# Extra PE-busy matmuls into bank PA in the segment loop of the tensor engine program

A Trainium2 kernel in raw Bass, reviewed for correctness before it was run.

## The reference

~~~python
import numpy as np
import jax
import jax.numpy as jnp
def _softmax(x, axis=-1):
    return jax.nn.softmax(x, axis=axis)
def _gelu(x):
    return jax.nn.gelu(x, approximate=True)
def _silu(x):
    return jax.nn.silu(x)
def _sigmoid(x):
    return jax.nn.sigmoid(x)
def _layernorm(x, axis=-1, eps=1e-05):
    m = jnp.mean(x, axis=axis, keepdims=True)
    v = jnp.var(x, axis=axis, keepdims=True)
    return (x - m) / jnp.sqrt(v + eps)
def _scatter_add(tgt, idx, src, axis=0):
    return tgt.at[idx].add(src)
def _segment_sum(src, seg, n):
    return jax.ops.segment_sum(src, seg, n)
kernel_name = 'mk_seq_preln_d1_jaxref_r8_3629d3'
def setup_inputs(seed: int=0):
    np.random.seed(seed)
    _w = jnp.asarray
    def _L0_attn_setup():
        import jax, jax.numpy as jnp
        import numpy as np
        D_MODEL = 128
        D_STATE = 16
        D_CONV = 4
        EXPAND = 2
        D_INNER = D_MODEL * EXPAND
        def soft_clamp(x, lo, hi, sharp):
            c = (hi + lo) / 2.0
            r = (hi - lo) / 2.0
            return jnp.tanh((x - c) / (r + 1e-08) * sharp) / sharp * r + c
        key = jax.random.key(seed)
        ks = jax.random.split(key, 9)
        B, L = (2, 128)
        x = jax.random.normal(ks[0], (B, L, D_MODEL), jnp.float32)
        norm_w = jnp.ones((D_MODEL,), jnp.float32)
        W_in = jax.random.normal(ks[1], (2 * D_INNER, D_MODEL), jnp.float32) * 0.02
        conv_w = jax.random.normal(ks[2], (D_INNER, 1, D_CONV), jnp.float32) * 0.02
        conv_b = jnp.zeros((D_INNER,), jnp.float32)
        W_dt = jax.random.normal(ks[3], (D_INNER, D_INNER), jnp.float32) * 0.02
        b_dt = jnp.full((D_INNER,), -2.0, jnp.float32)
        W_B = jax.random.normal(ks[4], (D_STATE, D_INNER), jnp.float32) * 0.02
        W_C = jax.random.normal(ks[5], (D_STATE, D_INNER), jnp.float32) * 0.02
        A_log = jax.random.normal(ks[6], (D_INNER, D_STATE), jnp.float32) * 0.1
        D_param = jnp.full((D_INNER,), 0.1, jnp.float32)
        W_out = jax.random.normal(ks[7], (D_MODEL, D_INNER), jnp.float32) * 0.02
        residual_scale = jnp.asarray(0.3, jnp.float32)
        return dict(x=x, norm_w=norm_w, W_in=W_in, conv_w=conv_w, conv_b=conv_b, W_dt=W_dt, b_dt=b_dt, W_B=W_B, W_C=W_C, A_log=A_log, D_param=D_param, W_out=W_out, residual_scale=residual_scale)
    _L0_attn_in = _L0_attn_setup()
    def _L0_ffn_setup():
        import jax, jax.numpy as jnp
        import numpy as np
        key = jax.random.key(seed)
        k1, k2, k3, k4 = jax.random.split(key, 4)
        B, T, M = (4, 256, 128)
        E, F = (16, 512)
        x = jax.random.normal(k1, (B, T, M), dtype=jnp.float32) * 0.02
        Wg = jax.random.normal(k2, (M, E), dtype=jnp.float32) * 0.02
        w1 = jax.random.normal(k3, (E, M, F), dtype=jnp.float32) * 0.02
        w2 = jax.random.normal(k4, (E, F, M), dtype=jnp.float32) * 0.02
        return {'x': x, 'Wg': Wg, 'w1': w1, 'w2': w2}
    _L0_ffn_in = _L0_ffn_setup()
    _d = {'L0_attn_x': _L0_attn_in['x'], 'L0_attn_norm_w': _L0_attn_in['norm_w'], 'L0_attn_W_in': _L0_attn_in['W_in'], 'L0_attn_conv_w': _L0_attn_in['conv_w'], 'L0_attn_conv_b': _L0_attn_in['conv_b'], 'L0_attn_W_dt': _L0_attn_in['W_dt'], 'L0_attn_b_dt': _L0_attn_in['b_dt'], 'L0_attn_W_B': _L0_attn_in['W_B'], 'L0_attn_W_C': _L0_attn_in['W_C'], 'L0_attn_A_log': _L0_attn_in['A_log'], 'L0_attn_D_param': _L0_attn_in['D_param'], 'L0_attn_W_out': _L0_attn_in['W_out'], 'L0_attn_residual_scale': _L0_attn_in['residual_scale'], 'L0_ffn_Wg': _L0_ffn_in['Wg'], 'L0_ffn_w1': _L0_ffn_in['w1'], 'L0_ffn_w2': _L0_ffn_in['w2']}
    _x0 = _d['L0_attn_x']
    _d['L0_attn_x'] = jax.random.normal(jax.random.fold_in(jax.random.key(seed), 1), (8, 512, 128), dtype=_x0.dtype)
    del _x0
    return _d
def reference(L0_attn_x, L0_attn_norm_w, L0_attn_W_in, L0_attn_conv_w, L0_attn_conv_b, L0_attn_W_dt, L0_attn_b_dt, L0_attn_W_B, L0_attn_W_C, L0_attn_A_log, L0_attn_D_param, L0_attn_W_out, L0_attn_residual_scale, L0_ffn_Wg, L0_ffn_w1, L0_ffn_w2):
    def _L0_attn_ref(x, norm_w, W_in, conv_w, conv_b, W_dt, b_dt, W_B, W_C, A_log, D_param, W_out, residual_scale):
        import jax, jax.numpy as jnp
        import numpy as np
        D_MODEL = 128
        D_STATE = 16
        D_CONV = 4
        EXPAND = 2
        D_INNER = D_MODEL * EXPAND
        def soft_clamp(x, lo, hi, sharp):
            c = (hi + lo) / 2.0
            r = (hi - lo) / 2.0
            return jnp.tanh((x - c) / (r + 1e-08) * sharp) / sharp * r + c
        B, L, _ = x.shape
        var = jnp.mean(x * x, axis=-1, keepdims=True)
        xn = x * jax.lax.rsqrt(var + 1e-06) * norm_w
        proj = xn @ W_in.T
        x_branch, gate = (proj[..., :D_INNER], proj[..., D_INNER:])
        xc = jax.lax.conv_general_dilated(jnp.swapaxes(x_branch, 1, 2), conv_w, (1,), [(D_CONV - 1, 0)], dimension_numbers=('NCH', 'OIH', 'NCH'), feature_group_count=D_INNER)
        xc = xc + conv_b[None, :, None]
        xc = jnp.swapaxes(xc, 1, 2)
        xc = xc * jax.nn.sigmoid(xc)
        dt = soft_clamp(jax.nn.softplus(xc @ W_dt.T + b_dt), 0.001, 0.1, 0.5)
        Bp = xc @ W_B.T
        Cp = xc @ W_C.T
        A = -jnp.exp(soft_clamp(A_log, -5.0, 5.0, 0.5))
        dt_A = soft_clamp(dt[..., None] * A[None, None], -8.0, 8.0, 0.5)
        dA = jnp.exp(dt_A)
        dB = dt[..., None] * Bp[:, :, None, :]
        h0 = jnp.zeros((B, D_INNER, D_STATE), jnp.float32)
        def step(h, inp):
            dA_t, dB_t, x_t, C_t, t = inp
            h = h * dA_t + dB_t * x_t[:, :, None]
            nrm = jnp.sqrt(jnp.sum(h * h, axis=(1, 2), keepdims=True))
            fac = jnp.minimum(20.0 / (nrm + 1e-08), 1.0)
            h = jnp.where(t % 10 == 0, h * fac, h)
            y = jnp.einsum('bdn,bn->bd', h, C_t) + D_param * x_t
            return (h, y)
        xs = (jnp.swapaxes(dA, 0, 1), jnp.swapaxes(dB, 0, 1), jnp.swapaxes(xc, 0, 1), jnp.swapaxes(Cp, 0, 1), jnp.arange(L))
        _, ys = jax.lax.scan(step, h0, xs)
        x_ssm = jnp.swapaxes(ys, 0, 1)
        x_out = x_ssm * (gate * jax.nn.sigmoid(gate)) @ W_out.T
        scale = jax.nn.sigmoid(residual_scale) * 0.5
        return x + scale * x_out
    def _L0_ffn_ref(x, Wg, w1, w2):
        import jax, jax.numpy as jnp
        import numpy as np
        d = x.shape[-1]
        xr = x.reshape(-1, d)
        S = xr.shape[0]
        E = Wg.shape[1]
        C = (S + E - 1) // E
        gate = jax.nn.softmax(xr @ Wg, axis=-1)
        idx = jnp.argmax(gate, axis=1)
        gates_s = jnp.take_along_axis(gate, idx[:, None], axis=1)[:, 0]
        onehot = jax.nn.one_hot(idx, E, dtype=jnp.int32)
        loc = jnp.sum((jnp.cumsum(onehot, axis=0) - 1) * onehot, axis=1)
        valid = loc < C
        loc_pad = jnp.minimum(loc, C)
        dispatched = jnp.zeros((E, C + 1, d), dtype=x.dtype).at[idx, loc_pad].set(xr)
        dispatched = dispatched[:, :C]
        h = jax.nn.relu(jnp.einsum('ecm,emf->ecf', dispatched, w1))
        expert_out = jnp.einsum('ecf,efm->ecm', h, w2)
        gathered = expert_out[idx, jnp.minimum(loc, C - 1)]
        combined = gathered * (gates_s * valid.astype(x.dtype))[:, None]
        return combined.reshape(x.shape)
    x = L0_attn_x
    x = x + _L0_attn_ref(_layernorm(x, axis=-1), L0_attn_norm_w, L0_attn_W_in, L0_attn_conv_w, L0_attn_conv_b, L0_attn_W_dt, L0_attn_b_dt, L0_attn_W_B, L0_attn_W_C, L0_attn_A_log, L0_attn_D_param, L0_attn_W_out, L0_attn_residual_scale)
    x = x + _L0_ffn_ref(_layernorm(x, axis=-1), L0_ffn_Wg, L0_ffn_w1, L0_ffn_w2)
    return x
_drawn_inputs = setup_inputs
def setup_inputs(seed=0):
    import zlib
    import numpy as np
    out = dict(_drawn_inputs(seed))
    spreads = {'L0_attn_norm_w': (1.0, 0.6),
     'L0_attn_conv_b': (0.0, 0.8),
     'L0_attn_b_dt': (-2.0, 0.6),
     'L0_attn_D_param': (0.10000000149011612, 0.6)}
    factors = {'L0_attn_W_in': 8.0,
     'L0_attn_conv_w': 8.0,
     'L0_attn_W_dt': 8.0,
     'L0_attn_W_B': 8.0,
     'L0_attn_W_C': 8.0,
     'L0_attn_A_log': 8.0,
     'L0_attn_W_out': 8.0,
     'L0_ffn_Wg': 8.0,
     'L0_ffn_w1': 8.0,
     'L0_ffn_w2': 8.0}
    for name, (base, spread) in spreads.items():
        noise = np.random.default_rng([zlib.crc32(name.encode()), seed]).standard_normal(out[name].shape)
        drawn = base * np.exp(spread * noise) if base else spread * noise
        out[name] = jnp.asarray(drawn.astype(out[name].dtype))
    for name, factor in factors.items():
        out[name] = (out[name] * factor).astype(out[name].dtype)
    return out
~~~

## The kernel before

This version passed the check below.

Parts that the change does not touch are left out, as marked.

~~~python
from contextlib import ExitStack
import concourse.bass as bass
from concourse import mybir
ALU = mybir.AluOpType
ACT = mybir.ActivationFunctionType
AX_X = mybir.AxisListType.X
F32 = mybir.dt.float32
BF16 = mybir.dt.bfloat16
I32 = mybir.dt.int32
P = 128
SEG = 10
SLOT = SEG + 1
SPW = 6
HALF = 3
WIN = SPW * SEG
COLS = WIN + 1
TAPS = 4
GRID = WIN + TAPS
RING = 3
LNK = 11
NO_TOKEN = 65536.0
MAX_NORM = 20.0
E_MAX = 2.0 ** 57
# ... lines 24 to 27 left out
def mamba_moe(nc, x, norm_w, W_in, conv_w, conv_b, W_dt, b_dt, W_B, W_C, A_log, D_param, W_out,
              residual_scale, Wg, w1, w2, out):
    B, T, DM = x.shape
    DI, NST = A_log.shape
    E, _, F = w1.shape
    H = DI // P
    RH = NST * B
    ROWS = H * RH
    NSEG = (T + SEG - 1) // SEG
    NWIN = (NSEG + SPW - 1) // SPW
    TILES = B * GRID // P
    TOK = B * T
    NT = TOK // P
    CAP = (TOK + E - 1) // E
    FC = F // P
    CT = CAP // P
    assert DM == P and TILES * P == 512 and CAP == 256 and NWIN == 9 and B * SEG * H == 160
    BS = B * SEG
    GRAN = [(0, 82), (82, 128), (128, 210), (210, ROWS)]
    NG = len(GRAN)
    SQROW = 208
    CP0 = 12
    CGRP = [(0, 6), (6, 12)]
    NP = NST - CP0
    with ExitStack() as ctx:
        def sb(name, shape, dt=F32):
            return ctx.enter_context(nc.sbuf_tensor(name, shape, dt))
        def sem(name):
            return ctx.enter_context(nc.semaphore(name))
        def dram(name, shape):
            return nc.dram_tensor(name, shape, F32, kind="Internal").ap()
        xpad = dram("xpad", (TOK + GRID, DM))
        b_d = dram("b_d", (NWIN, SPW, NST, BS))
        c_d = dram("c_d", (NWIN, SPW, NP, BS))
        cdg_d = dram("cdg_d", (2, SPW, CP0, CP0, BS))
        b0_d = dram("b0_d", (NST, B))
        xx_d = dram("xx_d", (NWIN, P, TILES * DM))
# ... lines 65 to 68 left out
        bound_w = sb("bound_w", [P, 1])
        ones_w = sb("ones_w", [P, P])
        wT = sb("wT", [P, 18, P])
        conv_c = sb("conv_c", [P, H, TAPS])
# ... lines 73 to 94 left out
        h = sb("h", [P, RING, ROWS * SLOT])
        scr = sb("scr", [P, RING * (NST + NP) * BS])
        bb = scr[:, 0:RING * NST * BS].rearrange("p (r c) -> p r c", r=RING)
        cc4 = scr[:, RING * NST * BS:].rearrange("p (r c) -> p r c", r=RING)
        sqb = sb("sqb", [P, ROWS])
        s_p = sb("s_p", [P, B])
# ... lines 101 to 123 left out
        b0b = sb("b0b", [P, NST, B])
        cs = sb("cs", [NST, SPW * BS])
        cdg = sb("cdg", [P, 2, CP0 * BS])
        yg = sb("yg", [P, 2, H, B, GRID])
        h2b = sb("h2b", [P, TILES, DM])
        h2T = sb("h2T", [P, TILES, P])
        lgb = sb("lgb", [P, TILES, E])
        ps = ctx.enter_context(nc.psum_tensor("ps", [P, 8, 512], F32))
        CBANK = (3, 4)
        YB, PA, PB = 5, 6, 7
        FCOL = H * BS
        NCOL = FCOL + B
# ... lines 136 to 161 left out
        xT_done = sem("xT_done"); xnT_ready = sem("xnT_ready")
        xh_done = sem("xh_done"); g_done = sem("g_done"); x_read = sem("x_read"); tg_done = sem("tg_done")
        xc_ready = sem("xc_ready"); sg_made = sem("sg_made")
        dt_done = sem("dt_done"); bc_done = sem("bc_done"); dt_read = sem("dt_read"); e_capped = sem("e_capped")
# ... lines 166 to 174 left out
        y_done = sem("y_done"); yg_done = sem("yg_done"); pre_done = sem("pre_done")
        op_done = sem("op_done"); x1_done = sem("x1_done"); st2_done = sem("st2_done")
        rstd2_done = sem("rstd2_done"); h2_ready = sem("h2_ready"); h2T_done = sem("h2T_done")
        h2T_ready = sem("h2T_ready"); lg_done = sem("lg_done"); lg_ready = sem("lg_ready")
        stat_step = sem("stat_step"); stat2_step = sem("stat2_step")
        N_WLOAD = 11
        LAST_SEGS = NSEG - SPW * (NWIN - 1)
        LS = NSEG - 1
# ... lines 183 to 186 left out
        NS = E * CT
# ... lines 188 to 196 left out
        WR = 4
# ... lines 198 to 243 left out
        PRE, SLOTS, GATES = 0, 6, 7
# ... lines 245 to 256 left out
        LOCH = 4
# ... lines 258 to 414 left out
        def pe_tail(pe):
            pe.wait_ge(tot_ready, 1)
            pe.matmul(ps[:, PRE, 0:E], tri[:], tot, start=True, stop=True).then_inc(pre_mm, 1)
            pe.wait_ge(hi_ready, 2)
            pe.wait_ge(places_in, 1)
# ... lines 420 to 437 left out
            def up(e, k, loads):
# ... lines 439 to 441 left out
                for c in range(FC):
# ... lines 443 to 446 left out
                    ins = pe.matmul(ps[:, 2 + 2 * q + c // 2, (c % 2) * CAP:(c % 2 + 1) * CAP],
                                    w1s[:, k, c * P:(c + 1) * P], xTs[:, q, :], start=True, stop=True)
                    if c % 2:
                        ins.then_inc(up_done, 1)
# ... lines 451 to 461 left out
            for _ in range(10):
                pe.matmul(ps[:, PRE, 0:P], ident[:], ident[:], start=True, stop=True)
            turn(0, 0, 1)
            up(0, 0, 1)
# ... lines 466 to 485 left out
        def _(sp):
# ... lines 487 to 496 left out
            sp.dma_start(z[:, 16 * P:18 * P], W_out).then_inc(ld_w, 16)
            sp.dma_start(cbh[:], conv_b.rearrange("(k p) -> p k", p=P), allow_slow_non_contiguous=True).then_inc(ld_w, 16)
            sp.dma_start(bdt[:], b_dt.rearrange("(k p) -> p k", p=P), allow_slow_non_contiguous=True).then_inc(ld_w, 16)
            sp.dma_start(dpar[:], D_param.rearrange("(k p) -> p k", p=P), allow_slow_non_contiguous=True).then_inc(ld_w, 16)
            sp.dma_start(asc[:], A_log.rearrange("(k p) n -> p k n", p=P)).then_inc(ld_w, 16)
            sp.dma_start(nw[:], norm_w.rearrange("(p o) -> p o", o=1)).then_inc(ld_w, 16)
# ... lines 503 to 513 left out
            sp.dma_start(cdg_d.rearrange("q s k n c -> (q s k n c)").rearrange("(p c) -> p c", p=P),
                         cdg[:].rearrange("p q c -> p (q c)")[:, 0:2 * SPW * CP0 * CP0 * BS // P]).then_inc(st_cz, 16)
            def store_xx(v):
                sp.wait_ge(xx_made, v + 1)
                sp.dma_start(xx_d[v], xx[:].rearrange("p i m -> p (i m)")).then_inc(st_xx, 16)
            def store_bc(v):
# ... lines 520 to 523 left out
                sp.dma_start(c_d[v].rearrange("s n c -> n s c"),
                             cs[CP0:NST, :].rearrange("p (s c) -> p s c", c=BS)).then_inc(st_c, 16)
                at_least(sp, cb_done, 2 * SPW * (v - 1))
                if v == 0:
                    sp.wait_ge(st_cz, 16)
                d = cdg_d[v % 2]
                d = bass.AP(tensor=d.tensor, offset=d.offset,
                            ap=[[(CP0 + 1) * BS, CP0], [CP0 * CP0 * BS, SPW], [1, BS]])
                sp.dma_start(d, cs[0:CP0, :].rearrange("p (s c) -> p s c", c=BS)).then_inc(st_cd, 16)
            def spread_b(S):
                w, s = place_of(S)
                at_least(sp, bm_done, 4 * (S - RING + 1))
                sp.wait_ge(st_b, 16 * (w + 1))
                sp.dma_start(bb[:, S % RING, :], b_d[w, s].rearrange("(o n) c -> o (n c)", o=1)
                             .to_broadcast([P, NST * BS])).then_inc(ld_bb[S % RING], 16)
            def load_cd(S):
                w, s = place_of(S)
                at_least(sp, cb_done, 2 * (S - 1))
                sp.wait_ge(st_cd, 16 * (w + 1))
                sp.dma_start(cdg[0:CP0, S % 2, :],
                             cdg_d[w % 2, s].rearrange("k n c -> k (n c)")).then_inc(ld_cd[S % 2], 16)
            def spread_cp(S):
# ... lines 546 to 548 left out
                sp.dma_start(cc4[:, S % RING, :], c_d[w, s].rearrange("(o n) c -> o (n c)", o=1)
                             .to_broadcast([P, NP * BS])).then_inc(ld_cc[S % RING], 16)
            def load_x(v):
                sp.wait_ge(xx_made, v)
# ... lines 553 to 620 left out
        def _(pool):
# ... lines 622 to 662 left out
            def products(S):
# ... lines 664 to 670 left out
                for hf in range(H):
                    us = cols(u[:, w % 2], hf)[:, :, SEG * s + 1:SEG * s + 1 + SEG]
                    for n0 in (0, nn):
                        o = hr[:, hf * RH + n0 * B:hf * RH + (n0 + nn) * B, 1:SLOT]
                        pool.tensor_tensor(
                            o.rearrange("p (n b) t -> p n b t", b=B),
                            us.unsqueeze(1).to_broadcast([P, nn, B, SEG]),
                            bb[:, S % RING, n0 * BS:(n0 + nn) * BS].rearrange("p (n b t) -> p n b t", b=B, t=SEG),
                            ALU.mult).then_inc(bm_done, 1)
            def c_last(S):
                pool.wait_ge(ld_cc[S % RING], 16 * (S // RING + 1))
                pool.wait_ge(gscan, NG * (S + 1))
                m = rows(h, S % RING).rearrange("p (f r) t -> p f r t", f=H)[:, :, CP0 * B:NST * B, 0:SEG]
                pool.tensor_tensor(m, m, cc4[:, S % RING, :].rearrange("p (r t) -> p r t", t=SEG)
                                   .unsqueeze(1).to_broadcast([P, H, NP * B, SEG]), ALU.mult).then_inc(cp_step, 1)
# ... lines 686 to 756 left out
        def _(act):
# ... lines 758 to 766 left out
            def evac_xT(v):
                act.wait_ge(xT_done, v + 1)
                at_least(act, g_done, 2 * v)
                act.copy(xnT[:].rearrange("p b t -> p (b t)"), bank(PA)).then_inc(xnT_ready, 1)
            def decay(G):
                S, g = G // NG, G % NG
# ... lines 773 to 794 left out
            def silu_x(v, hf):
# ... lines 796 to 798 left out
                act.wait_ge(xh_done, 2 * v + hf + 1)
                src = bankc((PA, PB)[hf])
                act.activation(thx[:, hf, :], src, ACT.Tanh, bias=cbh[:, hf:hf + 1])
                act.activation(xc[:, v % 3, hf, :], src, ACT.Identity, bias=cbh[:, hf:hf + 1]).then_inc(x_read, 1)
            def tanh_gate(v, hf):
                act.wait_ge(g_done, 2 * v + hf + 1)
                if hf == 0:
                    at_least(act, yg_done, SPW * (v - 1))
                act.activation(sgn[:, v % 2, hf, :], bankc((PA, PB)[hf]), ACT.Tanh).then_inc(tg_done, 1)
            def exp_dt(v, hf):
                at_least(act, u_done, H * (v - 1))
                act.wait_ge(dt_done, 2 * v + hf + 1)
                act.activation(dtb[:, v % 2, hf, :], bankc((PA, PB)[hf]), ACT.Exp,
                               bias=bdt[:, hf:hf + 1]).then_inc(dt_read, 1)
            def evac_bc(v):
# ... lines 814 to 883 left out
            for S in range(NSEG):
                w, s = place_of(S)
                v1, v2, o = w + 1, w + 2, w - 1
                prep, ln, out_ = v1 < NWIN, v2 < NWIN, o >= 0
                decay(NG * S + 2)
                decay(NG * S + 3)
                if s == 0:
                    if prep:
                        if w == 0:
                            silu_x(v1, 0)
                        silu_x(v1, 1)
                elif s == 1:
                    if prep:
                        exp_dt(v1, 0)
                        exp_dt(v1, 1)
                elif s == 2 and prep:
                    clamp_dt(v1)
                elif s == 3:
                    if prep:
                        tanh_gate(v1, 0)
                        tanh_gate(v1, 1)
# ... lines 905 to 928 left out
                if s == 2:
                    steps_tanh(w, 1, 30, 32)
                    if prep:
                        evac_bc(v1)
                if s == 3 and ln:
# ... lines 934 to 941 left out
                elif s == 1:
                    steps_tanh(w, 1, 23, 27)
                    if prep:
                        log_dt(v1)
                    steps_tanh(w, 1, 27, 29)
                elif s == 2:
                    if ln:
                        norm_x(v2)
                    if prep:
                        scale_dt(v1)
                    steps_tanh(v1, 0, 0, 1)
# ... lines 953 to 964 left out
        def _(dve):
# ... lines 966 to 976 left out
            dve.memset(yg[:], 0.0).then_inc(const_dve, 1)
            dve.memset(ones_w[:], 1.0)
            dve.memset(cdg[:], 0.0).then_inc(const_dve, 1)
            def ln_stats(v, src, b6, m2, ready, count, step, done):
                dve.wait_ge(ready, count)
# ... lines 982 to 1003 left out
            def make_xc(v, hf):
                dve.wait_ge(x_read, 2 * v + hf + 1)
                dve.scalar_tensor_tensor(out=xc[:, v % 3, hf, :], in0=thx[:, hf, :], scalar=1.0,
                                         in1=xc[:, v % 3, hf, :], op0=ALU.add, op1=ALU.mult).then_inc(xc_ready, 1)
# ... lines 1008 to 1010 left out
            def make_gate(v, hf):
                dve.wait_ge(tg_done, 2 * v + hf + 1)
                dve.scalar_tensor_tensor(out=sgn[:, v % 2, hf, :], in0=sgn[:, v % 2, hf, :], scalar=1.0,
                                         in1=bankc((PA, PB)[hf]), op0=ALU.add, op1=ALU.mult).then_inc(sg_made, 1)
            def sum_squares(k):
                dve.wait_ge(sq_done, 2 * k + 1)
# ... lines 1017 to 1031 left out
            def gate_y(S):
# ... lines 1033 to 1037 left out
                dve.tensor_tensor(
                    yg[:, w % 2].rearrange("p h b t -> p (h b) t")[:, :, 3 + SEG * s:3 + SEG * (s + 1)],
                    ps[:, YB, 0:H * BS].rearrange("p (r t) -> p r t", t=SEG),
                    sgn[:, w % 2].rearrange("p h (b c) -> p (h b) c", c=COLS)[:, :, SEG * s:SEG * (s + 1)],
                    ALU.mult).then_inc(yg_done, 1)
            def scan(S, g):
                G = NG * S + g
# ... lines 1045 to 1051 left out
            def c_mult(S, j, n0, n1):
                dve.wait_ge(cb_done, 2 * S + j + 1)
                dve.wait_ge(gscan, NG * (S + 1))
                bk, c0 = CBANK[j], (n0 - CGRP[j][0]) * BS
                m = rows(h, S % RING).rearrange("p (f r) t -> p f r t", f=H)[:, :, n0 * B:n1 * B, 0:SEG]
                dve.tensor_tensor(m, m, ps[:, bk, c0:c0 + (n1 - n0) * BS].rearrange("p (r t) -> p r t", t=SEG)
                                  .unsqueeze(1).to_broadcast([P, H, (n1 - n0) * B, SEG]),
                                  ALU.mult).then_inc(cm_done, (n1 - n0) // 3)
            def add_out(o):
                dve.wait_ge(op_done, o + 1)
                dve.wait_ge(ld_xx, 16 * (o + 1))
                dve.scalar_tensor_tensor(out=xxr[:].rearrange("p i m -> p (i m)"), in0=bank(PA), scalar=rs[:, 0:1],
                                         in1=xxr[:].rearrange("p i m -> p (i m)"), op0=ALU.mult,
                                         op1=ALU.add).then_inc(x1_done, 1)
            def out_stats(o):
                ln_stats(o, xxr, bst2, mv2, x1_done, o + 1, stat2_step, st2_done)
            def evac_lg(o):
                dve.wait_ge(lg_done, o + 1)
                at_least(dve, st_lg, 32 * o)
                dve.tensor_copy(lgb[:].rearrange("p i e -> p (i e)"), ps[:, PB, 0:TILES * E]).then_inc(lg_ready, 1)
            ln_in(0)
            dve.wait_ge(ld_w, 16 * N_WLOAD)
            for hf in range(H):
                for k in range(TAPS):
                    dve.tensor_scalar(nat[:, hf * TAPS + k, :], win_n[:, hf, :], conv_c[:, hf, k:k + 1], 0.5,
                                      ALU.mult, ALU.mult)
            dve.tensor_scalar(nat[:, 8:10, :], win_n[:, 2:4, :], 0.5, None, ALU.mult).then_inc(taps_ready, 1)
            norm_x(0)
            dve.wait_ge(wtr_done, 3)
            dve.tensor_scalar(wT[:, 0:8, :].rearrange("p (k c) m -> p k (c m)", k=2), ps[:, 0:2, :], nw[:, 0:1], None, ALU.mult)
            dve.tensor_scalar(wT[:, 8:10, :], ps[:, 2, 0:2 * P].rearrange("p (k c) -> p k c", c=P), nw[:, 0:1], None, ALU.mult)
            dve.tensor_copy(wT[:, 10:12, :], ps[:, 2, 2 * P:4 * P].rearrange("p (k c) -> p k c", c=P)).then_inc(w_ready, 1)
            dve.wait_ge(rs_s, 1)
            dve.tensor_scalar(rs[:], rs[:], 0.25, 0.25, ALU.mult, ALU.add).then_inc(rs_s, 1)
            dve.wait_ge(const_pool, 2)
            for hf in range(H):
                dve.tensor_scalar(diag_d[:, hf, :], ident[:], dpar[:, hf:hf + 1], None, ALU.mult).then_inc(rs_s, 1)
            ln_in(1)
            dve.wait_ge(w_ready, 2)
            for G in range(2):
                ins = dve.memset(region(G)[:, 0:(GRAN[G][1] - GRAN[G][0]) * SLOT].rearrange("p (r c) -> p r c", c=SLOT)[:, :, 0], 0.0)
            ins.then_inc(da_zero, 1)
            make_xc(0, 0)
            make_xc(0, 1)
            cap_e(0)
            norm_x(1)
            for hf in range(H):
                make_gate(0, hf)
            dve.wait_ge(st_pad, 32)
            dve.wait_ge(pre_done, 2)
            dve.tensor_copy(rows(h, 2)[:, :, 1], sqb[:]).then_inc(pre_done, 1)
            dve.wait_ge(pre_done, 3)
            h_first = rows(h, 2)[:, :, 1]
            dve.tensor_tensor(sqb[:].rearrange("p (b r) -> p r b", b=B), h_first.rearrange("p (r b) -> p r b", b=B),
                              h_first.rearrange("p (r b) -> p r b", b=B), ALU.mult).then_inc(sq_done, 1)
            sum_squares(0)
            take_norm(0)
            factor(0)
            restart(0, h_first)
            for S in range(NSEG):
                w, s = place_of(S)
                v1, v2, o = w + 1, w + 2, w - 1
                prep, out_ = v1 < NWIN, o >= 0
                last = S + 1 == NSEG
                scan(S, 0)
                scan(S, 1)
                if s == 0:
                    if prep:
                        make_xc(v1, 0)
                if s == 2 and out_:
                    add_out(o)
                if s == 3 and 0 <= o < NWIN - 2:
                    out_stats(o)
                if s == 5 and out_:
                    evac_lg(o)
                scan(S, 2)
                if s == 3 and prep:
                    make_gate(v1, 0)
                scan(S, 3)
                if S > 0:
                    gate_y(S - 1)
                if not last:
                    sum_squares(S + 1)
                c_mult(S, 0, 0, 3)
                if not last:
                    take_norm(S + 1)
                c_mult(S, 0, 3, 6)
                n0 = 6
                if s == 0 and prep:
                    make_xc(v1, 1)
                    if w == 0:
                        ln_in(2)
                elif s == 1 and prep:
                    cap_e(v1)
                elif s == 2 and w == NWIN - 1:
                    out_stats(o)
                elif s == 3 and prep:
                    make_gate(v1, 1)
                elif s == 4 and w + 3 < NWIN:
                    ln_in(w + 3)
                else:
                    c_mult(S, 1, 6, 9)
                    n0 = 9
                if not last:
                    factor(S + 1)
                c_mult(S, 1, n0, 12)
                if not last:
                    restart(S + 1, rows(h, S % RING)[:, :, SEG])
            gate_y(NSEG - 1)
            evac_lg(NWIN - 2)
            add_out(NWIN - 1)
            out_stats(NWIN - 1)
            evac_lg(NWIN - 1)
            dve_tail(dve)
        @block.tensor
        def _(pe):
            pe.wait_ge(const_pool, 2)
            pe.wait_ge(taps_ready, 1)
            pe.wait_ge(ld_w, 16 * N_WLOAD)
            pe.wait_ge(ld_bc, 32)
            for g in range(5):
                for k in range(4 * g, min(4 * g + 4, 18)):
                    ins = pe.transpose(ps[:, g, (k % 4) * P:(k % 4 + 1) * P], nat[:, k, :], ident[:])
                ins.then_inc(wtr_done, 1)
            def turn_x(v):
                pe.wait_ge(xn_ready, v + 1)
                if v > 0:
                    pe.wait_ge(sg_made, 2 * (v - 1) + 1)
                for i in range(TILES):
                    ins = pe.transpose(ps[:, PA, i * P:(i + 1) * P], xnb[:, i, :], ident[:])
                ins.then_inc(xT_done, 1)
            def project_x(v, hf, k0=0, k1=TAPS):
                if k0 == 0:
                    if hf == 0:
                        pe.wait_ge(xnT_ready, v + 1)
                    else:
                        at_least(pe, sg_made, 2 * v)
                        at_least(pe, lg_ready, v - 2)
                for k in range(k0, k1):
                    ins = pe.matmul(bankc((PA, PB)[hf]), wT[:, hf * TAPS + k, :], xnT[:, :, k:k + COLS],
                                    start=(k == 0), stop=(k == TAPS - 1))
                if k1 == TAPS:
                    ins.then_inc(xh_done, 1)
            def project_gate(v, hf):
                if hf == 0:
                    at_least(pe, x1_done, v - 1)
                    pe.wait_ge(dt_read, 2 * v + 1)
                else:
                    pe.wait_ge(cs_ready, v + 1)
                    pe.wait_ge(bsb_ready, v + 1)
                    if v == 0:
                        pe.wait_ge(b0_ready, 1)
                pe.matmul(bankc((PA, PB)[hf]), wT[:, 8 + hf, :], xnT[:, :, 3:GRID],
                          start=True, stop=True).then_inc(g_done, 1)
            def project_dt(v, hf, ih):
                pe.wait_ge(xc_ready, 2 * v + ih + 1)
                pe.wait_ge(x_read, 2 * v + hf + 1)
                ins = pe.matmul(bankc((PA, PB)[hf]), wT[:, 10 + hf * H + ih, :], xc[:, v % 3, ih, :],
                                start=(ih == 0), stop=(ih == H - 1))
                if ih == H - 1:
                    ins.then_inc(dt_done, 1)
            def project_bc(v, ih):
                pe.wait_ge(dt_read, 2 * (v + 1))
                ins = pe.matmul(bankc(PB), wT[:, 14 + ih, :], xc[:, v % 3, ih, :], start=(ih == 0), stop=(ih == H - 1))
                if ih == H - 1:
                    ins.then_inc(bc_done, 1)
            def project_out(o):
                if o == NWIN - 1:
                    pe.wait_ge(yg_done, NSEG)
                    pe.wait_ge(x1_done, o)
                else:
                    pe.wait_ge(yg_done, SPW * (o + 1))
                    if o + 2 < NWIN:
                        pe.wait_ge(dt_read, 2 * (o + 2) + 1)
                    else:
                        pe.wait_ge(sg_made, 2 * (o + 1) + 1)
                for i in range(TILES):
                    for hf in range(H):
                        ins = pe.matmul(ps[:, PA, i * P:(i + 1) * P],
                                        yg[:, o % 2, hf].rearrange("p b t -> p (b t)")[:, i * P:(i + 1) * P],
                                        wT[:, 16 + hf, :], start=(hf == 0), stop=(hf == H - 1))
                ins.then_inc(op_done, 1)
            def turn_h2(o):
                pe.wait_ge(h2_ready, o + 1)
                if o + 2 < NWIN:
                    pe.wait_ge(sg_made, 2 * (o + 3))
                else:
                    pe.wait_ge(sg_made, 2 * NWIN)
                    pe.wait_ge(lg_ready, o)
                for i in range(TILES):
                    ins = pe.transpose(ps[:, PB, i * P:(i + 1) * P], h2b[:, i, :], ident[:])
                ins.then_inc(h2T_done, 1)
            def route(o):
                pe.wait_ge(h2T_ready, o + 1)
                for i in range(TILES):
                    ins = pe.matmul(ps[:, PB, i * E:(i + 1) * E], h2T[:, i, :], wg_s[:], start=True, stop=True)
                ins.then_inc(lg_done, 1)
            def norm_sum(k):
                pe.wait_ge(red_done, k + 1)
                at_least(pe, h0_ready, k)
                pe.matmul(ps[0:B, YB, NCOL:NCOL + 1], s_p[:], bound_w[:], start=True, stop=True).then_inc(nrm_done, 1)
            def norm_spread(k):
                pe.wait_ge(rec_done, k + 1)
                pe.matmul(ps[:, YB, FCOL:FCOL + B], fac8[:, 0:1].to_broadcast([B, P]), ident[0:B, 0:B],
                          start=True, stop=True).then_inc(fac_done, 1)
            def spread_c(S, j):
                if j == 0:
                    pe.wait_ge(ld_cd[S % 2], 16 * (S // 2 + 1))
                at_least(pe, cm_done, 4 * S + (-2, 0)[j])
                n0, n1 = CGRP[j]
                pe.matmul(ps[:, CBANK[j], 0:(n1 - n0) * BS], ones_w[:], cdg[:, S % 2, n0 * BS:n1 * BS],
                          start=True, stop=True).then_inc(cb_done, 1)
            def sum_states(S, n0, n1):
                hr = rows(h, S % RING).rearrange("p (f r) t -> p f r t", f=H)
                for n in range(n0, n1):
                    pe.matmul(ps[:, YB, 0:H * BS], ident[:], hr[:, :, n * B:(n + 1) * B, 0:SEG],
                              start=(n == 0), stop=False)
            def sum_y(S):
                w, s = place_of(S)
                pe.wait_ge(cm_done, 4 * S + 4)
                pe.wait_ge(h0_ready, min(S + 2, NSEG))
                at_least(pe, yg_done, S)
                sum_states(S, 0, CP0)
                pe.wait_ge(cp_done, S + 1)
                sum_states(S, CP0, CP0 + 1)
                for hf in range(H):
                    ins = pe.matmul(ps[:, YB, hf * BS:(hf + 1) * BS], diag_d[:, hf, :],
                                    xc[:, w % 3, hf, :].rearrange("p (b c) -> p b c", c=COLS)[:, :, SEG * s:SEG * (s + 1)],
                                    start=False, stop=(hf == H - 1))
                ins.then_inc(y_done, 1)
            turn_x(0)
            pe.wait_ge(w_ready, 2)
            pe.wait_ge(const_dve, 7)
            pe.wait_ge(asc_s, 4)
            for hf in range(H):
                project_x(0, hf)
            for hf in range(H):
                project_dt(0, hf, 0)
                project_dt(0, hf, 1)
            project_bc(0, 0)
            project_bc(0, 1)
            for hf in range(H):
                project_gate(0, hf)
            turn_x(1)
            norm_sum(0)
            norm_spread(0)
            for hf in range(H):
                project_x(1, hf)
            pe.wait_ge(rs_s, 4)
            for S in range(NSEG):
                w, s = place_of(S)
                v1, v2, o = w + 1, w + 2, w - 1
                prep, ln, out_ = v1 < NWIN, v2 < NWIN, o >= 0
                last = S + 1 == NSEG
                if S > 0:
                    sum_y(S - 1)
                spread_c(S, 0)
                if s in (0, 5):
                    spread_c(S, 1)
                if s == 2 and prep:
                    project_bc(v1, 1)
                if s == 3 and ln:
                    turn_x(v2)
                if s == (3 if w == NWIN - 1 else 4) and out_:
                    turn_h2(o)
                if s == 5 and ln:
                    project_x(v2, 1, 0, 1)
                if not last:
                    norm_sum(S + 1)
                if s not in (0, 5):
                    spread_c(S, 1)
                if s == 0 and prep:
                    project_dt(v1, 0, 0)
                if s == 1 and prep:
                    project_bc(v1, 0)
                if s == 3 and ln:
                    project_x(v2, 0, 0, 1)
                if s == 4 and ln:
                    project_x(v2, 0, 3, 4)
                if s == 5 and ln:
                    project_x(v2, 1, 1, 2)
                if not last:
                    norm_spread(S + 1)
                if s == 0 and prep:
                    project_dt(v1, 0, 1)
                    project_dt(v1, 1, 0)
                    project_dt(v1, 1, 1)
                if s == 1 and out_:
                    project_out(o)
                if s == 2 and prep:
                    project_gate(v1, 0)
                    project_gate(v1, 1)
                if s == 3 and ln:
                    project_x(v2, 0, 1, 3)
                if s == (3 if w == NWIN - 1 else 4) and out_:
                    route(o)
                if s == 5 and ln:
                    project_x(v2, 1, 2, 4)
            sum_y(NSEG - 1)
            project_out(NWIN - 1)
            turn_h2(NWIN - 1)
            route(NWIN - 1)
            pe_tail(pe)
_INS = ['L0_attn_x', 'L0_attn_norm_w', 'L0_attn_W_in', 'L0_attn_conv_w', 'L0_attn_conv_b', 'L0_attn_W_dt',
        'L0_attn_b_dt', 'L0_attn_W_B', 'L0_attn_W_C', 'L0_attn_A_log', 'L0_attn_D_param', 'L0_attn_W_out',
        'L0_attn_residual_scale', 'L0_ffn_Wg', 'L0_ffn_w1', 'L0_ffn_w2']
def kernel(**inputs):
    import numpy as _np
    import concourse.bacc as _bacc
    from concourse import mybir as _mybir
    from concourse.bass_utils import run_bass_kernel_spmd as _run
    nc = _bacc.Bacc("TRN2", target_bir_lowering=False, num_devices=1)
    arrays, args = {}, []
    for name in _INS:
        a = _np.ascontiguousarray(inputs[name])
        if a.ndim == 0:
            a = a.reshape(1)
        arrays[f"in_{name}_dram"] = a
        args.append(nc.dram_tensor(f"in_{name}_dram", a.shape, _mybir.dt.from_np(a.dtype), kind="ExternalInput").ap())
    shape = inputs['L0_attn_x'].shape
    args.append(nc.dram_tensor("out_0_dram", shape, _mybir.dt.float32, kind="ExternalOutput").ap())
    mamba_moe(nc, *args)
    r = _run(nc, [arrays], core_ids=[0])
    return r.results[0]["out_0_dram"]
~~~

## The change

The change gives the tensor engine extra matmuls in stretches of the segment loop where it would otherwise sit idle, so that its clock gate stays open for the real work. A helper `keep_clock(S)` repeats the broadcast product of `ones_w` and the current `cdg` slot and writes it to bank `PA` at moments when that bank holds nothing live. It runs once in segment 0 and twice in segment 2 of each window that prepares a successor. Waits on `x_read` and `x1_done` keep it behind the last readers of `PA`, and the result is never used.

~~~diff
--- before.py
+++ after.py
@@ -1260,8 +1260,10 @@
                 at_least(pe, cm_done, 4 * S + (-2, 0)[j])
                 n0, n1 = CGRP[j]
                 pe.matmul(ps[:, CBANK[j], 0:(n1 - n0) * BS], ones_w[:], cdg[:, S % 2, n0 * BS:n1 * BS],
                           start=True, stop=True).then_inc(cb_done, 1)
+            def keep_clock(S):
+                pe.matmul(ps[:, PA, 0:(CP0 // 2) * BS], ones_w[:], cdg[:, S % 2, 0:(CP0 // 2) * BS], start=True, stop=True)
             def sum_states(S, n0, n1):
                 hr = rows(h, S % RING).rearrange("p (f r) t -> p f r t", f=H)
                 for n in range(n0, n1):
                     pe.matmul(ps[:, YB, 0:H * BS], ident[:], hr[:, :, n * B:(n + 1) * B, 0:SEG],
@@ -1307,10 +1309,15 @@
                     sum_y(S - 1)
                 spread_c(S, 0)
                 if s in (0, 5):
                     spread_c(S, 1)
+                if s == 0 and prep:
+                    pe.wait_ge(x_read, 2 * v1 + 1)
+                    keep_clock(S)
                 if s == 2 and prep:
                     project_bc(v1, 1)
+                    at_least(pe, x1_done, o + 1)
+                    keep_clock(S)
                 if s == 3 and ln:
                     turn_x(v2)
                 if s == (3 if w == NWIN - 1 else 4) and out_:
                     turn_h2(o)
@@ -1323,8 +1330,10 @@
                 if s == 0 and prep:
                     project_dt(v1, 0, 0)
                 if s == 1 and prep:
                     project_bc(v1, 0)
+                if s == 2 and prep:
+                    keep_clock(S)
                 if s == 3 and ln:
                     project_x(v2, 0, 0, 1)
                 if s == 4 and ln:
                     project_x(v2, 0, 3, 4)
~~~

## The check

The check is the build for the chip, then a run in the instruction-level simulator with its race detector on. The run must end, and the outputs must be finite and agree with the reference within bounds. The ways it can end:

A. it passes
B. a data race: two accesses to the same memory (SBUF, PSUM or DRAM) that nothing orders, a PSUM bank conflict among them
C. a semaphore race: a wait that different increments can meet, or an increment or clear that is not ordered with a wait and can change what the wait sees
D. deadlock or hang: instructions wait on each other for ever, whether the build finds the cycle, the simulator stops, or the run times out
E. NaN or inf turns up in an output or on the way
F. wrong values: finite, but they differ from the reference by more than the check allows
G. a read of memory that was never written or still holds another tile's data, or an access out of bounds
H. the build refuses the kernel: no space, an operand or instruction that the hardware rules do not allow, or a check of the builder such as low-precision accumulation
I. the chip stops the program with an error

## The review, before the run

The new instruction writes `ps[:, PA, 0:480]` and reads `ones_w` and `cdg[:, S % 2, 0:480]`. It increments no semaphore. Each side is checked below.

**PA at s == 0.** The bank holds `project_x(v1, 0)`, which `silu_x(v1, 0)` reads twice on ACT. The second read increments `x_read`, and the new `pe.wait_ge(x_read, 2 * v1 + 1)` covers both reads. The next real write is `project_dt(v1, 0, 0)` with `start=True`, in PE order. Safe.

**PA at s == 2.** For w >= 1, `project_out(o)` fills PA at s == 1, and `add_out(o)` reads it and increments `x1_done`. The wait for `o + 1` matches. For w = 0 there is no `project_out` and the bound is 0. There `project_bc(v1, 1)`, just before, already waited `dt_read >= 2 * (v1 + 1)`, so `exp_dt(1, 0)` has left PA. `project_gate(v1, 0)` overwrites later. Safe.

**Accumulation bits.** A starting matmul clears the written-bits of the whole bank in its quadrants, as the Trainium skill's PSUM page states. No group is open in PA at these points: `project_x(v2, 0)` closes at s == 4, `project_out` at s == 1, and the `dt` group opens after the s == 0 call. Safe.

**Deadlock.** Both new waits are followed at once by `norm_sum(S + 1)`. That waits for `red_done` from `sum_squares(S + 1)`, which DVE reaches only after `make_xc(v1, 0)` at s == 0 and `add_out(o)` at s == 2. PE therefore already depended on both events. No new cycle.

**Shapes and initialisation.** `(CP0 // 2) * BS` is 6 * 80 = 480 fp32, which fits the 512-column bank. `cdg` is memset on all partitions, and `spread_c(S, 0)` has already waited for `ld_cd[S % 2]`. Safe.

**Release of the cdg slot.** This is the place that deserves the least trust. `cdg` has two slots. `load_cd(S + 2)` refills slot `S % 2` by DMA on partitions 0 to 11, and its guard is `at_least(sp, cb_done, 2 * (S - 1))` with S replaced by S + 2, so `cb_done >= 2 * (S + 1)`. That count is reached when both `spread_c(S, 0)` and `spread_c(S, 1)` have completed. Before the change those two were the last readers of the slot, so the guard was exact.

At s == 0 both calls are issued first (`if s in (0, 5): spread_c(S, 1)`), and `keep_clock(S)` follows. Take S = 0: `cb_done` is 2 after the two spreads, and `load_cd(2)` asks for exactly 2 plus the already stored window 0. PE then stands at `x_read >= 3` while SP is free to overwrite `cdg[0:12, 0, :]`, which the next matmul reads. The same holds at S = 6, 12 and so on to 42.

At s == 2 the first call sits before `spread_c(S, 1)`, so that matmul's later increment covers it. The second call comes after it. For S = 2 `cb_done` is already 6, which is what `load_cd(4)` waits for, so this read is also unordered against the DMA.

Another chain might order them: `keep_clock(S)`, then `norm_sum(S + 1)`, then DVE restart and `scan(S + 1)`, then `c_last(S + 1)` on Pool, then an SP wait. Going by its ring of three, that would protect only something like `spread_cp(S + 4)`. SP would have to issue that before `load_cd(S + 2)`, which its prefetch depth makes implausible. `spread_b` waits on `bm_done` from products issued earlier. Part of the SP loop is not shown, so this is not fully closed, but it would have to hold at every one of the sixteen places.

**Numerics.** The product lands in PA and is overwritten before any read, so a torn read cannot reach an output. The fault would appear as a reported read/write race on SBUF, not as wrong values.

Chances: A 0.13, B 0.80, C 0.01, D 0.02, E 0.005, F 0.015, G 0.01, H 0.005, I 0.005.

Forecast: B

## The result

The version failed with a data race.

~~~text
RaceCondition: Single-core race (core 0)
READ(cdg) without proper synchronization with prior op WRITE(cdg) that updates ld_cd0 to 32, but this READ only waited on ld_cd0 >= 16. The prior op is SDMA packets on HWDGE queue of SP (qSPDynamicHW) engines 0,1,2,3,4,5,6,7,8,9,10,11 (#38 on engine 0).
Prior Instruction I-117 :  SP DMACopy wait:S[st_cd]>=16 out=[dt.float32@cdg_set:[[1920, 12], [1, 960]]] in=[dt.float32@cdg_d_set+23040:[[960, 12], [1, 960]]] queue=qSPDynamicHW mode=Copy oob_is_err=True cce_op=AluOpType.bypass single_packet=False ant_dge_precooked=True  update:S[ld_cd0]+=16
Current Instruction I-6949 :  PE Matmult wait:S[x_read]>=3 out=[dt.float32@ps_set+3072:[[4096, 128], [1, 480]]] in=[dt.float32@cdg_set:[[1920, 128], [1, 480]], dt.float32@ones_w_set:[[128, 128], [1, 128]]] start_tensor_calc=True stop_tensor_calc=True tile_size=(128, 128) tile_position=(0, 0) 
~~~

## The repair

A later version passed the same check. Against the failing version:

~~~diff
--- before.py
+++ after.py
@@ -1255,20 +1255,20 @@
                 pe.matmul(ps[:, YB, FCOL:FCOL + B], fac8[:, 0:1].to_broadcast([B, P]), ident[0:B, 0:B],
                           start=True, stop=True).then_inc(fac_done, 1)
             def spread_c(S, j):
                 if j == 0:
                     pe.wait_ge(ld_cd[S % 2], 16 * (S // 2 + 1))
                 at_least(pe, cm_done, 4 * S + (-2, 0)[j])
                 n0, n1 = CGRP[j]
                 pe.matmul(ps[:, CBANK[j], 0:(n1 - n0) * BS], ones_w[:], cdg[:, S % 2, n0 * BS:n1 * BS],
                           start=True, stop=True).then_inc(cb_done, 1)
-            def keep_clock(S):
-                pe.matmul(ps[:, PA, 0:(CP0 // 2) * BS], ones_w[:], cdg[:, S % 2, 0:(CP0 // 2) * BS], start=True, stop=True)
+            def keep_clock():
+                pe.matmul(bank(PA), ones_w[:], wT[:, 0:4, :].rearrange("p k c -> p (k c)"), start=True, stop=True)
             def sum_states(S, n0, n1):
                 hr = rows(h, S % RING).rearrange("p (f r) t -> p f r t", f=H)
                 for n in range(n0, n1):
                     pe.matmul(ps[:, YB, 0:H * BS], ident[:], hr[:, :, n * B:(n + 1) * B, 0:SEG],
                               start=(n == 0), stop=False)
             def sum_y(S):
                 w, s = place_of(S)
                 pe.wait_ge(cm_done, 4 * S + 4)
                 pe.wait_ge(h0_ready, min(S + 2, NSEG))
@@ -1306,39 +1306,39 @@
                 prep, ln, out_ = v1 < NWIN, v2 < NWIN, o >= 0
                 last = S + 1 == NSEG
                 if S > 0:
                     sum_y(S - 1)
                 spread_c(S, 0)
                 if s in (0, 5):
                     spread_c(S, 1)
                 if s == 0 and prep:
                     pe.wait_ge(x_read, 2 * v1 + 1)
-                    keep_clock(S)
+                    keep_clock()
                 if s == 2 and prep:
                     project_bc(v1, 1)
                     at_least(pe, x1_done, o + 1)
-                    keep_clock(S)
+                    keep_clock()
                 if s == 3 and ln:
                     turn_x(v2)
                 if s == (3 if w == NWIN - 1 else 4) and out_:
                     turn_h2(o)
                 if s == 5 and ln:
                     project_x(v2, 1, 0, 1)
                 if not last:
                     norm_sum(S + 1)
                 if s not in (0, 5):
                     spread_c(S, 1)
                 if s == 0 and prep:
                     project_dt(v1, 0, 0)
                 if s == 1 and prep:
                     project_bc(v1, 0)
                 if s == 2 and prep:
-                    keep_clock(S)
+                    keep_clock()
                 if s == 3 and ln:
                     project_x(v2, 0, 0, 1)
                 if s == 4 and ln:
                     project_x(v2, 0, 3, 4)
                 if s == 5 and ln:
                     project_x(v2, 1, 1, 2)
                 if not last:
                     norm_spread(S + 1)
                 if s == 0 and prep:
~~~

## Why

**The fault.** `keep_clock(S)` reads `cdg[:, S % 2, 0:(CP0 // 2) * BS]`, but it increments nothing that the refill of that slot waits for. The slot is released by a count: `load_cd` waits on `at_least(sp, cb_done, 2 * (S - 1))`, and on `st_cd` for its source. That count covers the two `spread_c` matmuls of a segment and what PE issued before the second of them, but no read issued after it.

**The order of events in the tool's message.**

- The reading matmul waits for `S[x_read]>=3`. In `pe.wait_ge(x_read, 2 * v1 + 1)` that means v1 = 1, so w = 0 and s = 0. This is `keep_clock(0)`, reading slot 0 in columns 0 to 479.
- The DMA's source offset is 23040. One s-step of `cdg_d` is 12 * 12 * 80 = 11520 elements, so this is s = 2 in half 0. It raises `ld_cd0` to 32, the second load of slot 0. It is therefore `load_cd(2)`, writing partitions 0 to 11 and columns 0 to 959 of slot 0.
- `load_cd(2)` needs `cb_done >= 2` and `st_cd >= 16`. At s = 0 the line `if s in (0, 5):` puts `spread_c(S, 1)` ahead of the new call, so `cb_done` is already 2 while PE stands at `x_read >= 3`.
- SP is then free to refill the slot. In the simulated order the write came before the read. PE's last wait on this slot's loads was `spread_c(0, 0)`'s `ld_cd0 >= 16`, which does not cover the write that raises the count to 32.

**Other sites.** By the same count the second call at s = 2 is also uncovered. It follows `spread_c(2, 1)`, so `cb_done` can already be 6, which is what `load_cd(4)` asks for. The first call at s = 2 precedes `spread_c(S, 1)`, and the later increment covers it, since matmuls complete in program order. The run reported only the S = 0 pair, so the other sites rest on counting.

**The repair.** The line that cures it is the new matmul: its moving operand is `wT[:, 0:4, :]` instead of `cdg`. These weights are written during setup, and PE passes `pe.wait_ge(w_ready, 2)` before the loop. The loop code shown only reads them. In the loop code shown the `spread_c` matmuls are again the only readers of `cdg`, so the `cb_done` guard is exact once more. The conflicting access is gone, so this is a cure and not a silenced report.

Dropping the parameter `S` and editing the three call sites follow from that. Writing `bank(PA)` with 512 columns instead of 480 has no part in the race. The waits on `x_read` and `x1_done` are unchanged.

**Not settled.** No run shows whether the s = 2 site would have been reported by itself, or whether some later window happens to be ordered by lines left out.

## On a chip

Probably only the checker objects: a torn read of `cdg` would put wrong numbers into bank `PA`, and the code shown overwrites that bank with a starting matmul (`project_dt(v1, 0, 0)` or `project_gate(v1, 0)`) before anything reads it. This rests on the code and on the Trainium skill's page "PSUM — Partial Sum Buffer", by which such a matmul overwrites rather than adds. No run on a chip is shown.

## The review in hindsight

The review was right, and for the right reason. The deciding step was to recompute the guard for the slot's next user: "`load_cd(S + 2)` refills slot `S % 2`", hence `cb_done >= 2 * (S + 1)`, a count that the two `spread_c` calls reach without the new reader. It named S = 0, the wait `x_read >= 3` and `load_cd(2)`, and these are the instructions in the message. It also separated the covered first call at s = 2 from the uncovered second one.

It left open a chain through the Pool engine and SP that might have ordered the two. The run settles that for S = 0: no such order exists there. The other fifteen places it counted remain unproved by the run.

## What to carry to other kernels

When an added instruction reads a buffer that is reused in turn, find the wait that lets the next writer in and check that its count can be reached only after the new read. A read whose result is thrown away still needs this, because the race detector judges the access and not the use. Filler work is best fed from operands that nothing rewrites during the loop, as the repaired version does. Check each call site by itself: the same helper can be covered before the last counted reader and uncovered after it.
